# A change to a kernel

A Trainium2 kernel in raw Bass. Each change is traced through the code before it is run; then its result is given, and at the end why.

## The inputs

From the reference program:

~~~python
kernel_name = 'mk_gnn_preln_d4_gnn_r16_f1f02d'
~~~

The reference program's inputs, by name, type and shape:

~~~text
x: float32 [6250, 128]
src: int32 [100000]
dst: int32 [100000]
edge_attr_128: float32 [100000, 128]
edge_type_2: int32 [100000]
edge_type_200: int32 [100000]
L0_gnn_W1: float32 [128, 128]
L0_gnn_W2: float32 [128, 128]
L0_gnn_W3: float32 [128, 128]
L0_gnn_re_attention_weight: float32 [200]
L0_gnn_u: float32 [384]
L0_gnn_en_weight: float32 [128, 128]
L0_gnn_re_weight: float32 [128, 128]
L0_gnn_re_specific_attention: float32 [128]
L1_gnn_W: float32 [128, 128]
L1_gnn_att_src: float32 [8, 16]
L1_gnn_att_dst: float32 [8, 16]
L1_gnn_bias: float32 [128]
L2_gnn_w_self_W: float32 [128, 128]
L2_gnn_w_self_b: float32 [128]
L2_gnn_w_nei_W: float32 [128, 128]
L2_gnn_w_edge_W: float32 [128, 128]
L3_gnn_W_data: float32 [128, 128]
L3_gnn_b_data: float32 [128]
L3_gnn_W_control: float32 [128, 128]
L3_gnn_b_control: float32 [128]
L3_gnn_W_self: float32 [128, 128]
L3_gnn_b_self: float32 [128]
~~~

## The kernel

This version passes the check below. Parts that the changes do not touch are left out, as marked.

~~~python
from contextlib import ExitStack
import concourse.bass as bass
from concourse import mybir
ALU = mybir.AluOpType
ACT = mybir.ActivationFunctionType
F32 = mybir.dt.float32
BF16 = mybir.dt.bfloat16
I32 = mybir.dt.int32
AX_X = mybir.AxisListType.X
RMAX = bass.bass_isa.ReduceOp.max
RADD = bass.bass_isa.ReduceOp.add
N = 6250
D = 128
# ... lines 14 to 19 stand in the diff
WN = 256
NT0 = E // 128 + NW
NTL = (E + NW * 142) // 128
NTB = 7
# ... lines 24 to 30 stand in the diff
NC1 = NL1 // 16
LAG0 = GS + 10
LAG1 = 33
class Count:
    def __init__(self, sem):
        self.sem, self.n, self.at = sem, 0, {}
    def one(self, name=None):
        self.n += 1
        if name is not None:
            self.at[name] = self.n
        return 1
def program(nc, x, src, dst, edge_attr_128, edge_type_2, edge_type_200,
# ... lines 43 to 47 left out
    with ctx:
        def sb(name, shape, dt=F32):
            return ctx.enter_context(nc.sbuf_tensor(name, shape, dt))
        def sem(name):
            return ctx.enter_context(nc.semaphore(name))
        def dram(name, shape, dt=F32):
# ... lines 54 to 57 left out
        RA = sb("RA", [128, 6528])
        RB = sb("RB", [128, NW * 292])
        RC = sb("RC", [128, 6528])
# ... lines 61 to 78 left out
        TRI = sb("TRI", [128, 128])
        ONES = sb("ONES", [128, 128])
# ... lines 81 to 89 left out
        ST = sb("ST", [128, 640])
        SI = sb("SI", [128, 64], I32)
        RDEG = sb("RDEG", [128, NT])
        CUM0 = sb("CUM0", [128, NW])
        TWI = sb("TWI", [128, 16], I32)
        PS = [ctx.enter_context(nc.psum_tensor(f"PS{i}", [128, 512], F32)) for i in range(8)]
# ... lines 96 to 100 left out
        REC0 = dram("REC0", (NTB * 128 * 128, 1), I32)
        REC1 = dram("REC1", (E + 128, 1), I32)
        RECX = dram("RECX", (E // 16 + 1, 128), I32)
        RECA = dram("RECA", (E, 2), I32)
        RECB = dram("RECB", (E, 2), I32)
        EA = dram("EA", (E, D))
        TW0 = dram("TW0", (NTB, 128), I32)
        TW1 = dram("TW1", (NTB, 128), I32)
        TBT = dram("TBT", (NTB, 128), I32)
        KFD = dram("KFD", (128, NTB * 128))
        I3D = dram("I3D", (128, NTB * 128), I32)
        ATTD = dram("ATTD", (128, NW * WN))
        (iW1, iW2, iW3, iEN, iRE, iGW, iSS, iNE, iED, iDA, iCO, iSE) = range(12)
        s_const = sem("constants")
# ... lines 115 to 121 stand in the diff
        s_gen_get = [sem(f"gen_get{i}") for i in range(2)]
        s_gen_rows = [sem(f"gen_rows{i}") for i in range(2)]
        s_gen_rec = sem("gen_rec")
        s_v1, s_recx = sem("rec1_stored"), sem("recx_stored")
        s_tput, s_wtab = sem("tables_put"), sem("windows_load")
        s_rr, s_rl = sem("rec_rows"), sem("rec_end")
        s_put = [sem(f"scatter{i}") for i in range(8)]
# ... lines 129 to 159 left out
        s_wtr_t = sem("wtr_t")
        s_attl, s_own_t, own = sem("att_load"), sem("own_t"), Count(sem("own_v"))
# ... lines 162 to 185 stand in the diff
        RR = RC[:, 0:NTB * 128].rearrange("p (b l) -> p b l", l=128)
        RRI = RR.bitcast(I32)
        RL = RC[:, NTB * 128:NTB * 128 + 128].bitcast(I32)
        RLF = RC[:, NTB * 128 + 128:NTB * 128 + 256]
        HNF = HN[:, :, :].rearrange("p a b -> p (a b)")
        KR = [HNF[:, k * 896:(k + 1) * 896].rearrange("p (b l) -> p b l", l=128) for k in range(5)]
        DI1 = HNF[:, 5 * 896:6 * 896].bitcast(I32).rearrange("p (b l) -> p b l", l=128)
        GD = GR[:, 0:32 * 128].rearrange("p (a d) -> p a d", d=128)
        ATT = RB[:, 0:NW * WN]
        ACC = RA[:, 0:NW * WN]
        HF = HN[:, :, 0:128]
        R0 = RC[:, 0:NTB * 128].rearrange("p (b l) -> p b l", l=128)
        K0 = [RC[:, (k + 1) * 896:(k + 2) * 896].rearrange("p (b l) -> p b l", l=128) for k in range(3)]
        DI0 = RC[:, 4 * 896:5 * 896].bitcast(I32).rearrange("p (b l) -> p b l", l=128)
        TYP, KEYA = SC1, SC1
        wsel_s = RC[:, 5 * 896:5 * 896 + 2 * NREL]
        V3R, U3B = RC[:, 5376 + 512:5376 + 640], RC[:, 5376 + 640:5376 + 768]
        RET, V1B = ST[:, 500:628], RC[:, 512:640]
        PB = RB[:, 0:NW * WN]
        S0, QE = SC1, SC2
        MG, FG, ZG = ST[:, 0:80], ST[:, 80:160], ST[:, 160:240]
        GM, SW = ST[:, 240:320], ST[:, 320:352]
        MR = ST[0:1, 352:356]
# ... lines 209 to 262 left out
        ROW_PASSES = (NTL, NT0, NT0, NT0, NT0, NL1, NTL, NTL)
# ... lines 264 to 266 left out
        before = {}
        for k_ in (ATTR, SUM0, SUM0 + 1, SUM0 + 2, MEAN, TYPED):
            before[k_] = sum(ROW_PASSES[i] for i in before)
        def window(e, regs, tab, t):
            if t % 16 == 0:
                e.load(regs, tab[0:1, t:t + 16])
            return e.snap(regs[t % 16], min_val=0, max_val=NW - 1)
        block = ctx.enter_context(nc.Block())
        @block.vector
        def _(v):
# ... lines 277 to 290 stand in the diff
                v.wait_ge(c.sem, c.n)
                v.tensor_copy(tmp, tot).then_inc(c.sem, c.one())
                if padded:
                    ti = SI[:, 8:8 + nb]
                    v.wait_ge(c.sem, c.n)
                    v.tensor_scalar(ti, tot, 127.0, None, ALU.add).then_inc(c.sem, c.one())
                    v.wait_ge(c.sem, c.n)
                    v.tensor_scalar(ti, ti, 7, None, ALU.arith_shift_right).then_inc(c.sem, c.one())
                    v.wait_ge(c.sem, c.n)
                    v.tensor_copy(tmp, ti).then_inc(c.sem, c.one())
                v.wait_ge(c.sem, c.n)
                v.tensor_tensor_scan(cum, ONES[:, 0:nb], tmp, 0.0, ALU.mult, ALU.add).then_inc(c.sem, c.one())
                v.wait_ge(c.sem, c.n)
                v.tensor_tensor(tmp, cum, tmp, ALU.subtract).then_inc(c.sem, c.one())
                v.wait_ge(c.sem, c.n)
# ... lines 306 to 343 stand in the diff
            own_done(prep)
            v.tensor_tensor(v1, v1, wi, ALU.bitwise_or).then_inc(prep.sem, prep.one())
            own_done(prep)
# ... lines 347 to 388 stand in the diff
                for b in range(1, NW):
                    v.wait_ge(prep.sem, prep.n)
# ... lines 391 to 393 left out
            v.tensor_copy(tf, SI[:, 0:NTB]).then_inc(prep.sem, prep.one())
            windows(cum0, W0F)
            v.tensor_copy(CUM0[:, :], cum0).then_inc(prep.sem, prep.one())
            v.tensor_copy(TWI[:, 0:NTB], W0F).then_inc(prep.sem, prep.one("tw0"))
            tot1, nt1, cum1, st1, sh1 = (ST[:, 384 + 32 * k:384 + 32 * k + NW] for k in range(5))
            v.tensor_scalar(wi, slot(1), 8, None, ALU.arith_shift_right).then_inc(prep.sem, prep.one())
            own_done(prep)
            v.tensor_copy(wk, wi).then_inc(prep.sem, prep.one())
            v.memset(cnt1, 0.0).then_inc(prep.sem, prep.one())
# ... lines 403 to 411 stand in the diff
            v.tensor_tensor_scan(st1, ONES[:, 0:NW], tot1, 0.0, ALU.mult, ALU.add).then_inc(prep.sem, prep.one())
            own_done(prep)
            v.tensor_copy(ti, st1).then_inc(prep.sem, prep.one())
            own_done(prep)
            v.tensor_scalar(ti, ti, 4, 4, ALU.arith_shift_right, ALU.logical_shift_left).then_inc(prep.sem, prep.one())
# ... lines 417 to 420 left out
            v.tensor_tensor(nt1[:, 1:NW], st1[:, 1:NW], al1[:, 0:NW - 1], ALU.subtract).then_inc(prep.sem, prep.one())
# ... lines 422 to 424 left out
            v.tensor_scalar(ti, ti, 7, None, ALU.arith_shift_right).then_inc(prep.sem, prep.one())
# ... lines 426 to 428 left out
            v.tensor_tensor_scan(cum1, ONES[:, 0:NW], nt1, 0.0, ALU.mult, ALU.add).then_inc(prep.sem, prep.one())
# ... lines 430 to 436 left out
            v.tensor_tensor(nt1[:, 1:NW], sh1[:, 1:NW], sh1[:, 0:NW - 1], ALU.subtract).then_inc(prep.sem, prep.one())
# ... lines 438 to 447 left out
            v.tensor_scalar(BTF, BTF, float(E), None, ALU.min).then_inc(prep.sem, prep.one())
            own_done(prep)
            v.tensor_scalar(BTA, BTF, float(LAST), None, ALU.min).then_inc(prep.sem, prep.one())
# ... lines 451 to 455 left out
            v.tensor_copy(TWI[:, 8:8 + NTB], W1F).then_inc(prep.sem, prep.one())
            v.tensor_scalar(BTF, BTF, 0.0625, None, ALU.mult).then_inc(prep.sem, prep.one())
            own_done(prep)
            v.tensor_copy(SI[:, 44:44 + NTB], BTF).then_inc(prep.sem, prep.one())
            v.tensor_copy(SI[:, 52:52 + NTB], BTA).then_inc(prep.sem, prep.one("tb"))
            own_done(prep)
            def decode(di, dst_f, srci, sh, mask):
                if mask is None:
                    v.tensor_scalar(di, srci, sh, None, ALU.arith_shift_right).then_inc(prep.sem, prep.one())
                else:
                    v.tensor_scalar(di, srci, sh, mask, ALU.arith_shift_right, ALU.bitwise_and).then_inc(prep.sem, prep.one())
# ... lines 467 to 469 left out
            v.wait_ge(s_rr, 16 * NTB)
# ... lines 471 to 480 left out
            v.tensor_scalar(RL, RL, 14, None, ALU.arith_shift_right).then_inc(prep.sem, prep.one())
# ... lines 482 to 508 left out
            def wsel(t):
                if t >= 2:
                    v.wait_ge(s_wsel, t - 1)
                v.scalar_tensor_tensor(out=wsel_s[:, (t % 2) * NREL:(t % 2 + 1) * NREL], in0=IOTA[:, 0:NREL],
                                       scalar=TYP[:, t:t + 1], in1=RELB[:, :], op0=ALU.is_equal, op1=ALU.mult,
                                       accum_out=WE0[:, t:t + 1]).then_inc(s_wsel, 1)
# ... lines 515 to 522 left out
            def sum_pass(i, acc, tab, key, weighted=False, choose=False, own_terms=False):
                n, base = ROW_PASSES[i], before[i]
                for t in range(n + 2):
                    if t < n:
# ... lines 527 to 534 left out
                        if t >= 4:
                            v.wait_ge(s_mm, base + t - 3)
# ... lines 537 to 539 left out
                        else:
                            v.tensor_scalar(OH[:, t % 4, :], IOTA[:, :], key[:, t:t + 1], None,
                                            ALU.is_equal).then_inc(s_oh, 1)
                    if t >= 2:
                        k = t - 2
                        w = window(v, regs, tab, k)
                        v.wait_ge(s_mm, base + k + 1)
                        if k:
                            v.wait_ge(s_ad, base + k)
                        sl = acc[:, bass.ds(w * WN, WN)]
                        v.tensor_tensor(sl, sl, PS[k % 4][:, 0:WN], ALU.add).then_inc(s_ad, 1)
                v.wait_ge(s_ad, base + n)
# ... lines 552 to 575 left out
            v.memset(RA[:, NP:NW * WN], 0.0).then_inc(misc.sem, misc.one())
# ... lines 577 to 603 left out
            for g in range(13):
                k0, k1 = 4 * g, min(4 * g + 4, NT)
                v.wait_ge(s_hn, 26 + g + 1)
                for k in range(k0, k1):
                    if k >= 2 and k % 2 == 0:
                        v.wait_ge(s_tq, k)
                    v.scalar_tensor_tensor(out=OH[:, k % 2, 0:128], in0=HN[:, k, 0:128], scalar=1.0, in1=V3R,
                                           op0=ALU.mult, op1=ALU.mult, accum_out=HN[:, k, 128:129]).then_inc(s_tq, 1)
# ... lines 612 to 629 left out
            def score(t):
# ... lines 631 to 633 left out
                v.scalar_tensor_tensor(out=junk[:, t % 2, :], in0=IOTA[:, :], scalar=KEY0[:, t:t + 1],
                                       in1=PB[:, bass.ds(w * WN, WN)], op0=ALU.is_equal, op1=ALU.mult,
                                       accum_out=S0[:, t:t + 1]).then_inc(s_score, 1)
            def group_step(g, k):
# ... lines 638 to 654 left out
                elif k == 5:
                    v.wait_ge(soft.sem, soft.n)
                    v.tensor_reduce(GM[:, g:g + 1], QE[:, sl], AX_X, ALU.max).then_inc(s_gmax, 1)
                elif k == 6:
                    v.wait_ge(s_gmax_t, g + 1)
                    v.tensor_reduce(MR[:, g % 4:g % 4 + 1], PS[4 + g % 2][0:1, 0:128], AX_X, ALU.max).then_inc(s_gm2, 1)
# ... lines 661 to 670 left out
            for t in range(NT0 + GS + LAG0 + 4):
# ... lines 672 to 678 left out
                if 0 <= a < NT0:
                    if a >= 4:
                        v.wait_ge(s_oh0, a - 3)
                    v.tensor_scalar(OHB[:, a % 4, :], IOTAB[:, :], KEY0[:, a:a + 1], None, ALU.is_equal).then_inc(s_ohb, 1)
# ... lines 683 to 701 left out
            v.tensor_reduce(COLS[:, 12:13], ZG[:, 0:NG], AX_X, ALU.add).then_inc(fin0.sem, fin0.one("z"))
            v.tensor_scalar(RC[:, 0:NG], IOTA[:, 0:NG], float(GS), None, ALU.mult).then_inc(fin0.sem, fin0.one())
# ... lines 704 to 753 left out
            v.memset(RB[:, :], 0.0).then_inc(pre1.sem, pre1.one("sums"))
# ... lines 755 to 788 left out
            def chain_step(c, k):
                E_, G_ = ECH[c % 2], GRP[c % 3]
                fw, bw = F17[c % 2], F17[(c - 1) % 2]
                key = KEY1[0:1, 16 * c:16 * c + 1]
# ... lines 793 to 847 left out
                elif k == 18:
                    v.tensor_scalar(OHR, IOTA[0:1, :], key, None, ALU.is_equal).then_inc(chain.sem, chain.one())
                elif k == 19:
                    v.tensor_scalar(OHN, IOTA[0:1, :], key, None, ALU.not_equal).then_inc(chain.sem, chain.one(("ohr", c)))
# ... lines 852 to 867 left out
                else:
# ... lines 869 to 871 left out
                    v.tensor_copy(ST[:, 576:612], PS[7][:, 416:452]).then_inc(chain.sem, chain.one(("fac", c)))
# ... lines 873 to 891 left out
            for t in range(NL1 + LAG1 + 3):
                if t < NL1:
# ... lines 894 to 896 left out
                    v.tensor_scalar(OBR[:, t % 51, :], IOTAB[:, :], KEY1[:, t:t + 1], None, ALU.is_equal).then_inc(s_ob, 1)
# ... lines 898 to 960 left out
            v.tensor_copy(RC[:, 0:512], PS[4][:, :]).then_inc(post.sem, post.one())
            v.wait_ge(s_wtr_t, 2)
            v.tensor_copy(RC[:, 512:768], PS[5][:, 0:256]).then_inc(post.sem, post.one("wtr"))
# ... lines 964 to 1010 left out
            v.memset(RB[:, NP:NW * WN], 0.0).then_inc(post.sem, post.one())
# ... lines 1012 to 1020 left out
        def _(t_):
            def turn_four(bank, src_of, a, b, s):
                for k in range(a, b):
                    i = t_.transpose(bank[:, (k - a) * 128:(k - a + 1) * 128], src_of(k), IDENT[:, :])
# ... lines 1025 to 1035 stand in the diff
            with t_.If_ne(r_flag, 0):
                for r, nb in enumerate((16, 16, NW)):
# ... lines 1038 to 1047 stand in the diff
            t_.wait_ge(prep.sem, prep.at["rows"])
            columns(KR[3], (0, 1))
            columns(KR[4], (2, 3))
# ... lines 1051 to 1056 left out
            def sum_pass(i, own_terms=False):
                n, base = ROW_PASSES[i], before[i]
                for t in range(n):
                    if own_terms and t % 16 == 8 and t // 16 < NT:
# ... lines 1061 to 1065 left out
                        t_.matmul(PS[5][:, 0:128], RA[:, sl], WTR[0], start=True, stop=False)
                        t_.matmul(PS[5][:, 0:128], ONES[0:1, :], ROWS[0:1, 0:128], start=False, stop=True).then_inc(s_own_t, 1)
                    t_.wait_ge(s_oh, base + t + 1)
                    landed(t_, i, t)
                    if t >= 4:
                        t_.wait_ge(s_ad, base + t - 3)
# ... lines 1072 to 1118 left out
            t_.matmul(PS[5][:, 1:2], ONES[:, :], COLS[:, 8:9], start=True, stop=True).then_inc(s_misc_t, 1)
# ... lines 1120 to 1186 left out
            def chain_step(c, k):
# ... lines 1188 to 1197 left out
                elif k == 3:
                    t_.wait_ge(chain.sem, chain.at[("cf", c)])
                    t_.matmul(PS[7][:, 128:129], CFR, ONES[0:1, 0:1], start=True, stop=True).then_inc(s_ct, 1)
# ... lines 1201 to 1203 left out
                elif k == 5:
                    t_.wait_ge(chain.sem, chain.at[("cb", c)])
                    t_.matmul(PS[7][:, 384:385], CBR, ONES[0:1, 0:1], start=True, stop=True).then_inc(s_ct, 1)
# ... lines 1207 to 1272 left out
            for g in range(8):
                if g < 6:
                    neighbours(g + 1)
                if g:
                    turn_rows(3, g - 1)
                    k0, k1 = span8(g - 1)
                    for k in range(k0, k1):
# ... lines 1280 to 1282 left out
                        t_.matmul(PS[k % 4][:, 0:256], RA[:, k * 128:(k + 1) * 128], RC[:, 3 * 128:5 * 128], start=True, stop=False)
                        t_.matmul(PS[k % 4][:, 0:256], ONES[0:1, :], ROWS[0:1, 128:384], start=False, stop=True).then_inc(s_t3_t, 1)
            t_.wait_ge(s_te, 52)
            t_.wait_ge(s_t3, NT)
            for g in range(13):
# ... lines 1288 to 1290 left out
                t_.matmul(PS[4 + g % 4][:, 0:b - a], WTR[5], RA[:, a:b], start=True, stop=True).then_inc(s_self_t, 1)
            sum_pass(TYPED)
            all_added(TYPED)
            for t in range(NT):
                if t >= 4:
                    t_.wait_ge(s_out_v, t - 3)
# ... lines 1297 to 1305 stand in the diff
                a_.dma_start(COLS[:, k:k + 1], u[k * 128:(k + 1) * 128].rearrange("(p k) -> p k", k=1)).then_inc(s_par, 16)
            a_.dma_start(COLS[:, 3:4], re_att.rearrange("(p k) -> p k", k=1)).then_inc(s_par, 16)
# ... lines 1308 to 1311 left out
            for k, b in enumerate((w_self_b, b_data, b_control, b_self)):
# ... lines 1313 to 1317 left out
            def turned(i, g, to, free=None):
                k0, k1 = span8(g)
                for a, b in fours(k0, k1):
                    q = a // 4
                    a_.wait_ge(s_tr, 13 * i + q + 1)
                    a_.activation(to[:, a * 128:b * 128], PS[6 + q % 2][:, 0:(b - a) * 128], ACT.Relu).then_inc(s_te, 1)
            def relu_rows(i, g):
# ... lines 1325 to 1331 stand in the diff
                if g:
                    turned(0, g - 1, ACC)
                    relu_rows(0, g - 1)
            for layer in range(3):
# ... lines 1336 to 1341 left out
                for g in range(13):
                    a, b = 512 * g, min(512 * g + 512, NW * WN)
# ... lines 1344 to 1346 left out
            for g in range(13):
                a, b = 512 * g, min(512 * g + 512, NW * WN)
                a_.wait_ge(s_pb_t, g + 1)
                a_.activation(PB[:, a:b], PS[g % 4][:, 0:b - a], ACT.Copy).then_inc(s_pb, 1)
            for t in range(NT0 + GS + LAG0 + 4):
                g, r = divmod(t - GS - 8, GS)
                if r == 0 and 0 <= g < NG:
# ... lines 1354 to 1358 left out
                    a_.activation(S0[:, sl], QE[:, sl], ACT.Exp, accum_out=ZG[:, g:g + 1]).then_inc(s_exp, 1)
# ... lines 1360 to 1456 left out
        def _(p):
            def affine(t_, op, fill, pattern, cm, base):
                p.affine_select(out=t_, in_=t_, compare_op=op, fill=fill, base=base, pattern=pattern,
                                channel_multiplier=cm).then_inc(s_const, 1)
            p.memset(IDENT[:, :], 0.0).then_inc(s_const, 1)
            p.memset(TRI[:, :], 0.0).then_inc(s_const, 1)
            p.memset(ONES[:, :], 1.0).then_inc(s_const, 1)
            p.memset(BD[:, :], 1.0).then_inc(s_const, 1)
            p.wait_ge(s_const, 4)
            affine(IDENT[:, :], ALU.not_equal, 1.0, [[-1, 128]], 1, 0)
            affine(TRI[:, :], ALU.is_ge, 1.0, [[-1, 128]], 1, 0)
            affine(BD[:, :], ALU.is_ge, 0.0, [[-16, 8]], 1, 0)
            p.wait_ge(s_const, 7)
            affine(BD[:, :], ALU.is_ge, 0.0, [[16, 8]], -1, 15)
            p.iota(IOI[:, :], pattern=[[1, WN]], base=0, channel_multiplier=0).then_inc(s_const, 1)
            p.iota(SI[:, 0:NTB], pattern=[[128, NTB]], base=0, channel_multiplier=1).then_inc(s_const, 1)
            p.wait_ge(s_const, 9)
            p.tensor_copy(IOTA[:, :], IOI[:, :]).then_inc(s_const, 1)
            p.tensor_copy(IOTAB[:, :], IOI[:, :]).then_inc(s_const, 1)
            p.tensor_copy(IDENTB[:, :], IDENT[:, :]).then_inc(s_const, 1)
            p.memset(XS[:, NT - 1, :], 0.0).then_inc(s_const, 1)
# ... lines 1478 to 1485 stand in the diff
            with p.If_ne(r_flag, 0):
                p.iota(EID, pattern=[[1, EC]], base=0, channel_multiplier=EC).then_inc(s_gen_iota, 1)
                for r in range(3):
                    p.wait_ge(gen.sem, gen.at[f"pos{r}"])
                    for c in range(EC):
                        p.indirect_dma_start(BUFS[r % 2], bass.IndirectOffsetOnAxis(ap=GPI[:, c:c + 1], axis=0), VP[:, c, :],
                                             None).then_inc(s_gen_put, 16)
                p.wait_ge(gen.sem, gen.at["sorted"])
                for b in range(EC // 8):
# ... lines 1495 to 1497 left out
                    for k in range(8):
                        c = b * 8 + k
                        p.indirect_dma_start(GROWS[:, h * 8 + k, :], None, edge_attr_128,
# ... lines 1501 to 1523 stand in the diff
                for t in range(n):
                    if t >= 16:
                        p.wait_ge(s_mm, base + t - 15)
                    p.indirect_dma_start(GD[:, t % 16, :], None, table,
                                         bass.IndirectOffsetOnAxis(ap=idx[:, t:t + 1], axis=0)).then_inc(s_ring[t % 16], 16)
# ... lines 1529 to 1533 left out
            for t in range(NT0):
# ... lines 1535 to 1540 left out
                p.indirect_dma_start(RG0[:, s, :], None, TABQ,
                                     bass.IndirectOffsetOnAxis(ap=IDX0[:, t:t + 1], axis=0)).then_inc(s_ring[t % 16], 16)
            p.wait_ge(fin0.sem, fin0.at["z"])
            p.partition_all_reduce(COLS[:, 13:14], COLS[:, 12:13], 128, RADD).then_inc(s_fin_p, 1)
            p.wait_ge(s_tabg, 16 * 7)
            p.wait_ge(pre1.sem, pre1.at["sums"])
            for t in range(NL1):
# ... lines 1548 to 1551 left out
                p.indirect_dma_start(rows_of(t)[:, 0:136], None, TABG,
                                     bass.IndirectOffsetOnAxis(ap=IDX1[:, t:t + 1], axis=0)).then_inc(s_ring[t % 16], 16)
# ... lines 1554 to 1563 left out
            p.wait_ge(s_tabm[1], 16 * 3)
            p.wait_ge(s_i3l, 16)
# ... lines 1566 to 1575 stand in the diff
            s_.wait_ge(s_const, 16)
            for b in range(NTB):
                s_.dma_start(REC0[b * 16384:(b + 1) * 16384, :].rearrange("(p l) o -> p (l o)", l=128),
# ... lines 1579 to 1590 stand in the diff
                s_.wait_ge(gen.sem, gen.at["sorted"])
                s_.dma_start(REC1[0:E, :].rearrange("(p c) o -> p (c o)", c=EC), GKI).then_inc(s_gen_rec, 16)
                for b in range(EC // 8):
                    h = b % 2
                    s_.wait_ge(s_gen_get[h], 128 * (b // 2 + 1))
                    s_.dma_start(EA.rearrange("(p c) d -> p c d", c=EC)[:, b * 8:b * 8 + 8, :],
                                 GROWS[:, h * 8:h * 8 + 8, :]).then_inc(s_gen_rows[h], 16)
# ... lines 1598 to 1605 stand in the diff
            s_.dma_start(TW0.rearrange("b p -> p b"), TWI[:, 0:NTB], allow_slow_non_contiguous=True).then_inc(s_tput, 16)
            s_.wait_ge(s_tput, 16)
            s_.dma_start(WTAB0[0:1, :], TW0.rearrange("b p -> (b p)").rearrange("(a n) -> a n", a=1)).then_inc(s_wtab, 16)
            s_.wait_ge(prep.sem, prep.at["tb"])
            s_.dma_start(TW1.rearrange("b p -> p b"), TWI[:, 8:8 + NTB], allow_slow_non_contiguous=True).then_inc(s_tput, 16)
            s_.dma_start(TBT.rearrange("b p -> p b"), SI[:, 52:52 + NTB], allow_slow_non_contiguous=True).then_inc(s_tput, 16)
            s_.wait_ge(s_tput, 48)
            s_.dma_start(WTAB1[0:1, :], TW1.rearrange("b p -> (b p)").rearrange("(a n) -> a n", a=1)).then_inc(s_wtab, 16)
            s_.dma_start(RL, REC1[LAST:E, :].rearrange("(a l) o -> a (l o)", a=1).to_broadcast([128, 128])).then_inc(s_rl, 16)
# ... lines 1615 to 1619 left out
            with s_.If_eq(r_flag, 0):
                for t in range(NTL):
# ... lines 1622 to 1628 left out
                    s_.dma_start(GD[:, t % 16, :], edge_attr_128[bass.ds(b, 128), :]).then_inc(s_land[t % 8], 16)
            with s_.Else():
                for t in range(NTL):
# ... lines 1632 to 1638 left out
                    s_.dma_start(GD[:, t % 16, :], EA[bass.ds(b, 128), :]).then_inc(s_land[t % 8], 16)
            s_.wait_ge(s_ad, NTL)
            s_.dma_start(ATTD, ATT).then_inc(s_attd, 16)
            def put_rows(table, src_v, k0, k1, s):
                s_.dma_start(table.rearrange("(t p) d -> p t d", p=128)[:, k0:k1, :], src_v[:, k0:k1, :]).then_inc(s, 16)
# ... lines 1644 to 1651 stand in the diff
                    k0, k1 = span8(g)
                    s_.wait_ge(s_hn, 13 * layer + (k1 - 1) // 4 + 1)
# ... lines 1654 to 1700 left out
    for i, (shape, dtype) in enumerate(_OUTS):
# ... lines 1702 to 1706 left out
~~~

## The check

Each version is built for the chip and then run in the instruction-level simulator with its race detector on. The run must end, and the outputs must be finite and agree with the reference within bounds. A version can fail by a data race, a semaphore race, a deadlock, NaN or inf, wrong values, a read of memory that it has not written, or a refusal by the build. The simulator fills memory that was never written with NaN and refuses most reads of bytes that still belong to an earlier tile.

## Change 1, to the kernel above

~~~diff
--- before.py
+++ after.py
@@ -14,6 +14,11 @@
 E = 100000
 NREL = 200
 EP, EC = 125, 800
+SCOL = 782
+TAILC = E - 127 * SCOL
+CUT = 96
+DUMP = 7 * 16384 - 1
+FAR = 255 << 8
 NT = 49
 NP = NT * 128
 NW = 25
@@ -24,7 +29,7 @@
 BIG = 1.0e30
 PAD = 256 << 21
 LAST = E - 128
-SC_FIRST = 96
+SC_BRANCH, SC_FIRST = 88, 130
 GS = 11
 NG = -(-NT0 // GS)
 NL1 = 816
@@ -115,7 +120,7 @@
         s_src, s_dst, s_next, s_types = sem("src"), sem("dst"), sem("dst_next"), sem("types")
         s_x, s_par, s_pad = sem("x"), sem("params"), sem("pads")
         prep = Count(sem("prep_v"))
-        s_prep_t, s_flag = sem("prep_t"), sem("flag_max")
+        s_prep_t = sem("prep_t")
         s_join = sem("join")
         gen = Count(sem("gen_v"))
         s_gen_iota, s_gen_t, s_gen_load, s_gen_put = sem("gen_iota"), sem("gen_t"), sem("gen_load"), sem("gen_put")
@@ -162,24 +167,28 @@
         s_n3_t, s_n3, s_t3_t, s_t3 = sem("nei_t"), Count(sem("nei_v")), sem("tab3_t"), sem("tab3_a")
         s_bs, s_i3l, s_self_t, s_self = sem("b_self"), sem("i3_load"), sem("self_t"), sem("self_a")
         s_out_t, s_out_v, s_out = sem("out_t"), sem("out_v"), sem("out_put")
-        def edges(ap):
-            return ap.rearrange("(p c) -> p c", c=EC)
+        def load_edges(e, to, ap, s):
+            e.dma_start(to[0:127, :], ap[0:127 * SCOL].rearrange("(p c) -> p c", c=SCOL)).then_inc(s, 16)
+            e.dma_start(to[127:128, 0:TAILC], ap[127 * SCOL:E].rearrange("(p c) -> p c", p=1)).then_inc(s, 16)
         def slot(k, dt=I32):
-            v = RA[0:EP, k * EC:(k + 1) * EC]
+            v = RA[:, k * EC:k * EC + SCOL]
             return v if dt is F32 else v.bitcast(dt)
         def slotb(k, dt=I32):
-            v = RC[0:EP, k * EC:(k + 1) * EC]
+            v = RC[:, k * EC:k * EC + SCOL]
             return v if dt is F32 else v.bitcast(dt)
         work2 = RING[:, 0:6, :].rearrange("p a b -> p (a b)")[:, 0:EC]
         ringf = RING[:, 6:34, :].rearrange("p a b -> p (a b)")
         def rs(k):
+            return ringf[:, k * EC:k * EC + SCOL]
+        def rsg(k):
             return ringf[0:EP, k * EC:(k + 1) * EC]
         posi0, v0, v1 = slotb(4), slotb(5), slot(4)
         FLG = SI[:, 41:42]
+        FIRST = RB[:, 0:NW * CUT]
         BUFS = [RECA, RECB]
-        EID = rs(4).bitcast(I32)
+        EID = rsg(4).bitcast(I32)
         VP = RB[0:EP, 0:2 * EC].bitcast(I32).rearrange("p (c k) -> p c k", k=2)
-        GKI, GPI = rs(3).bitcast(I32), RB[0:EP, 4 * EC:5 * EC].bitcast(I32)
+        GKI, GPI = rsg(3).bitcast(I32), RB[0:EP, 4 * EC:5 * EC].bitcast(I32)
         GROWS = RB[0:EP, 5 * EC:5 * EC + 16 * 128].rearrange("p (a d) -> p a d", d=128)
         tf = ST[:, 320:327]
         cnt1 = ST[:, 352:352 + NW]
@@ -277,14 +286,15 @@
             def own_done(c):
                 if c.n:
                     v.wait_ge(c.sem, c.n)
-            def place(c, key, nb, padded, msk, scn, pos, posi, work, name, t_sem, t_val):
+            def place(c, key, nb, padded, msk, scn, pos, posi, work, name, t_sem, t_val, first=None):
+                ep, ec = key.shape
                 cnt, offs, tmp, tot = (work[:, 32 * k:32 * k + nb] for k in range(4))
                 cum = work[:, 128:128 + nb]
                 v.memset(work[:, :], 0.0).then_inc(c.sem, c.one())
                 for b in range(nb):
                     v.wait_ge(c.sem, c.n)
                     v.tensor_scalar(msk[b % 2], key, float(b), None, ALU.is_equal, ALU.add,
-                                    accum_out=cnt[0:EP, b:b + 1]).then_inc(c.sem, c.one())
+                                    accum_out=cnt[0:ep, b:b + 1]).then_inc(c.sem, c.one())
                 c.at[name + "_counted"] = c.n
                 v.wait_ge(t_sem, t_val + 2)
                 v.tensor_copy(tot, PS[1][:, 0:nb]).then_inc(c.sem, c.one())
@@ -306,38 +316,54 @@
                 v.tensor_scalar(tmp, tmp, 128.0 if padded else 1.0, -1.0, ALU.mult, ALU.add).then_inc(c.sem, c.one())
                 v.wait_ge(c.sem, c.n)
                 v.tensor_tensor(offs, tmp, PS[0][:, 0:nb], ALU.add).then_inc(c.sem, c.one())
+                cut = CUT if first else 0
+                if first:
+                    for b in range(nb):
+                        m, q = msk[b % 2].bitcast(I32)[:, 0:cut], FIRST[:, b * cut:(b + 1) * cut]
+                        v.wait_ge(c.sem, c.n)
+                        v.tensor_scalar(m, key[:, 0:cut], float(b), None, ALU.is_equal).then_inc(c.sem, c.one())
+                        v.wait_ge(c.sem, c.n)
+                        v.tensor_tensor_scan(q, work2[0:ep, 0:cut], m, offs[0:ep, b:b + 1], ALU.mult, ALU.add).then_inc(c.sem, c.one())
+                        v.wait_ge(c.sem, c.n)
+                        v.copy_predicated(pos[:, 0:cut], m, q).then_inc(c.sem, c.one())
+                    v.wait_ge(c.sem, c.n)
+                    v.tensor_copy(posi[:, 0:cut], pos[:, 0:cut]).then_inc(c.sem, c.one(first))
                 for b in range(nb):
-                    m = msk[b % 2].bitcast(I32)
+                    m = msk[b % 2].bitcast(I32)[:, cut:ec]
+                    start = FIRST[:, (b + 1) * cut - 1:(b + 1) * cut] if first else offs[0:ep, b:b + 1]
                     v.wait_ge(c.sem, c.n)
-                    v.tensor_scalar(m, key, float(b), None, ALU.is_equal).then_inc(c.sem, c.one())
+                    v.tensor_scalar(m, key[:, cut:ec], float(b), None, ALU.is_equal).then_inc(c.sem, c.one())
                     v.wait_ge(c.sem, c.n)
-                    v.tensor_tensor_scan(scn, work2[0:EP, :], m, offs[0:EP, b:b + 1], ALU.mult,
-                                         ALU.add).then_inc(c.sem, c.one())
+                    v.tensor_tensor_scan(scn[:, cut:ec], work2[0:ep, cut:ec], m, start, ALU.mult, ALU.add).then_inc(c.sem, c.one())
                     v.wait_ge(c.sem, c.n)
-                    v.copy_predicated(pos, m, scn).then_inc(c.sem, c.one())
+                    v.copy_predicated(pos[:, cut:ec], m, scn[:, cut:ec]).then_inc(c.sem, c.one())
                 v.wait_ge(c.sem, c.n)
-                v.tensor_copy(posi, pos).then_inc(c.sem, c.one(name))
+                v.tensor_copy(posi[:, cut:ec], pos[:, cut:ec]).then_inc(c.sem, c.one(name))
                 return cum
             wk, wscan, pos0, wi = rs(0), rs(1), rs(2), slotb(3)
             msk = [slotb(1, F32), slotb(2, F32)]
+            v.memset(RA[96:128, 0:4 * EC].bitcast(I32).rearrange("p (k c) -> p k c", c=EC)[:, :, TAILC:SCOL],
+                     FAR).then_inc(prep.sem, prep.one())
+            v.memset(slotb(0)[96:128, TAILC - 1:SCOL], FAR).then_inc(prep.sem, prep.one("tails"))
+            v.memset(work2, 1.0).then_inc(prep.sem, prep.one())
+            v.memset(pos0, float(DUMP)).then_inc(prep.sem, prep.one())
+            v.wait_ge(s_src, 32)
+            own_done(prep)
+            v.tensor_scalar(wi, slot(0), 8, None, ALU.arith_shift_right).then_inc(prep.sem, prep.one())
+            own_done(prep)
+            v.tensor_copy(wk, wi).then_inc(prep.sem, prep.one())
+            v.tensor_scalar(v0, slot(0), 255, 21, ALU.bitwise_and, ALU.logical_shift_left).then_inc(prep.sem, prep.one())
+            v.wait_ge(s_dst, 32)
+            own_done(prep)
+            v.tensor_scalar(wi, slot(1), 8, None, ALU.logical_shift_left).then_inc(prep.sem, prep.one())
+            own_done(prep)
+            v.tensor_tensor(v0, v0, wi, ALU.bitwise_or).then_inc(prep.sem, prep.one())
+            v.wait_ge(s_types, 64)
+            own_done(prep)
+            v.tensor_tensor(v0, v0, slot(2), ALU.bitwise_or).then_inc(prep.sem, prep.one("v0"))
             v.wait_ge(s_const, 16)
-            v.memset(work2, 1.0).then_inc(prep.sem, prep.one())
-            v.wait_ge(s_src, 16)
-            v.tensor_scalar(wi, slot(0), 8, None, ALU.arith_shift_right).then_inc(prep.sem, prep.one())
-            own_done(prep)
-            v.tensor_copy(wk, wi).then_inc(prep.sem, prep.one())
-            v.memset(pos0, 0.0).then_inc(prep.sem, prep.one())
-            own_done(prep)
-            cum0 = place(prep, wk, NW, True, msk, wscan, pos0, posi0, ST[:, 0:160], "pos", s_prep_t, 0)
-            own_done(prep)
-            v.tensor_scalar(v0, slot(0), 255, 21, ALU.bitwise_and, ALU.logical_shift_left).then_inc(prep.sem, prep.one())
-            v.wait_ge(s_dst, 16)
-            v.tensor_scalar(wi, slot(1), 8, None, ALU.logical_shift_left).then_inc(prep.sem, prep.one())
-            own_done(prep)
-            v.tensor_tensor(v0, v0, wi, ALU.bitwise_or).then_inc(prep.sem, prep.one())
-            v.wait_ge(s_types, 32)
-            own_done(prep)
-            v.tensor_tensor(v0, v0, slot(2), ALU.bitwise_or).then_inc(prep.sem, prep.one("v0"))
+            own_done(prep)
+            cum0 = place(prep, wk, NW, True, msk, wscan, pos0, posi0, ST[:, 0:160], "pos", s_prep_t, 0, first="pos_first")
             own_done(prep)
             v.tensor_scalar(wi, slot(3), 0.0, None, ALU.not_equal).then_inc(prep.sem, prep.one())
             v.tensor_scalar(v1, slot(1), 14, None, ALU.logical_shift_left).then_inc(prep.sem, prep.one())
@@ -347,42 +373,42 @@
             v.tensor_scalar(wi, slot(0), 1, None, ALU.logical_shift_left).then_inc(prep.sem, prep.one())
             own_done(prep)
             v.tensor_tensor(v1, v1, wi, ALU.bitwise_or).then_inc(prep.sem, prep.one("v1"))
-            v.wait_ge(s_next, 48)
+            v.wait_ge(s_next, 32)
             own_done(prep)
             v.tensor_tensor(wi, slotb(0), slot(1), ALU.is_lt).then_inc(prep.sem, prep.one())
-            v.memset(ST[:, 620:621], 0.0).then_inc(prep.sem, prep.one())
-            own_done(prep)
-            v.tensor_reduce(ST[0:EP, 620:621], wi, AX_X, ALU.max).then_inc(prep.sem, prep.one("flag_max"))
-            v.wait_ge(s_flag, 1)
-            v.tensor_copy(FLG, ST[:, 621:622]).then_inc(prep.sem, prep.one("flag"))
+            own_done(prep)
+            v.tensor_reduce(ST[:, 620:621], wi, AX_X, ALU.max).then_inc(prep.sem, prep.one("flag_max"))
+            v.wait_ge(s_prep_t, 3)
+            v.tensor_copy(FLG, PS[3][:, 0:1]).then_inc(prep.sem, prep.one("flag"))
             own_done(prep)
             r_flag = v.alloc_register("flag_v")
             v.load([r_flag], FLG[0:1, 0:1])
             with v.If_ne(r_flag, 0):
                 g_msk = [RB[0:EP, 2 * EC:3 * EC], RB[0:EP, 3 * EC:4 * EC]]
                 v.wait_ge(s_gen_iota, 1)
-                v.tensor_copy(VP[:, :, 0], v1).then_inc(gen.sem, gen.one())
+                v.wait_ge(s_gen_load, 16)
+                v.tensor_copy(VP[:, :, 0], GKI).then_inc(gen.sem, gen.one())
                 v.tensor_copy(VP[:, :, 1], EID).then_inc(gen.sem, gen.one("vp"))
                 for r, (sh, nb) in enumerate(((14, 16), (18, 16), (22, NW))):
                     if r:
-                        v.wait_ge(s_gen_load, 16 * r)
+                        v.wait_ge(s_gen_load, 16 * r + 16)
                     own_done(gen)
                     v.tensor_scalar(GKI, VP[:, :, 0], sh, None, ALU.arith_shift_right).then_inc(gen.sem, gen.one())
                     if nb == 16:
                         own_done(gen)
                         v.tensor_scalar(GKI, GKI, 15, None, ALU.bitwise_and).then_inc(gen.sem, gen.one())
                     own_done(gen)
-                    v.tensor_copy(rs(0), GKI).then_inc(gen.sem, gen.one())
-                    v.memset(rs(2), 0.0).then_inc(gen.sem, gen.one())
+                    v.tensor_copy(rsg(0), GKI).then_inc(gen.sem, gen.one())
+                    v.memset(rsg(2), 0.0).then_inc(gen.sem, gen.one())
                     own_done(gen)
-                    place(gen, rs(0), nb, False, g_msk, rs(1), rs(2), GPI, ST[:, 160:320], f"pos{r}", s_gen_t, 2 * r)
-                v.wait_ge(s_gen_load, 48)
+                    place(gen, rsg(0), nb, False, g_msk, rsg(1), rsg(2), GPI, ST[:, 160:320], f"pos{r}", s_gen_t, 2 * r)
+                v.wait_ge(s_gen_load, 64)
                 own_done(gen)
                 v.tensor_copy(GKI, VP[:, :, 0]).then_inc(gen.sem, gen.one())
                 v.tensor_copy(GPI, VP[:, :, 1]).then_inc(gen.sem, gen.one("sorted"))
                 own_done(gen)
-            v.sem_inc(s_join, 1)
-            v.wait_ge(s_join, 4)
+                v.sem_inc(s_join, 1)
+                v.wait_ge(s_join, 4)
             W0F, W1F = ST[:, 328:335], ST[:, 336:343]
             def windows(cum, wout):
                 v.memset(wout, 0.0).then_inc(prep.sem, prep.one())
@@ -403,9 +429,9 @@
             for b in range(NW):
                 v.wait_ge(prep.sem, prep.n)
                 v.tensor_scalar(msk[0], wk, float(b), None, ALU.is_equal, ALU.add,
-                                accum_out=cnt1[0:EP, b:b + 1]).then_inc(prep.sem, prep.one())
+                                accum_out=cnt1[:, b:b + 1]).then_inc(prep.sem, prep.one())
             prep.at["cnt1"] = prep.n
-            v.wait_ge(s_prep_t, 3)
+            v.wait_ge(s_prep_t, 4)
             v.tensor_copy(tot1, PS[2][:, 0:NW]).then_inc(prep.sem, prep.one())
             ti, al1 = SI[:, 8:8 + NW], ST[:, 592:592 + NW]
             own_done(prep)
@@ -1025,11 +1051,14 @@
                     if k == b - 1:
                         i.then_inc(s, 1)
             def totals(counts, s):
-                t_.matmul(PS[0][:, 0:counts.shape[1]], TRI[0:EP, :], counts, start=True, stop=True).then_inc(s, 1)
-                t_.matmul(PS[1][:, 0:counts.shape[1]], ONES[0:EP, :], counts, start=True, stop=True).then_inc(s, 1)
+                ep, nb = counts.shape
+                t_.matmul(PS[0][:, 0:nb], TRI[0:ep, :], counts, start=True, stop=True).then_inc(s, 1)
+                t_.matmul(PS[1][:, 0:nb], ONES[0:ep, :], counts, start=True, stop=True).then_inc(s, 1)
             t_.wait_ge(s_const, 16)
             t_.wait_ge(prep.sem, prep.at["pos_counted"])
-            totals(ST[0:EP, 0:NW], s_prep_t)
+            totals(ST[:, 0:NW], s_prep_t)
+            t_.wait_ge(prep.sem, prep.at["flag_max"])
+            t_.matmul(PS[3][:, 0:1], ONES[:, :], ST[:, 620:621], start=True, stop=True).then_inc(s_prep_t, 1)
             t_.wait_ge(prep.sem, prep.at["flag"])
             r_flag = t_.alloc_register("flag_t")
             t_.load([r_flag], FLG[0:1, 0:1])
@@ -1038,10 +1067,10 @@
                     t_.wait_ge(gen.sem, gen.at[f"pos{r}_counted"])
                     totals(ST[0:EP, 160:160 + nb], s_gen_t)
                 t_.wait_ge(s_gen_t, 6)
-            t_.sem_inc(s_join, 1)
-            t_.wait_ge(s_join, 4)
+                t_.sem_inc(s_join, 1)
+                t_.wait_ge(s_join, 4)
             t_.wait_ge(prep.sem, prep.at["cnt1"])
-            t_.matmul(PS[2][:, 0:NW], ONES[0:EP, :], cnt1[0:EP, :], start=True, stop=True).then_inc(s_prep_t, 1)
+            t_.matmul(PS[2][:, 0:NW], ONES[:, :], cnt1[:, :], start=True, stop=True).then_inc(s_prep_t, 1)
             def columns(rows, banks):
                 for half, (a, b) in enumerate(((0, 4), (4, NTB))):
                     turn_four(PS[banks[half]], lambda k: rows[:, k, :], a, b, s_col_t)
@@ -1297,9 +1326,9 @@
                 t_.transpose(PS[t % 4][:, 0:128], AG[:, t * 128:(t + 1) * 128], IDENT[:, :]).then_inc(s_out_t, 1)
         @block.scalar
         def _(a_):
-            a_.dma_start(slotb(0)[0:124, :], dst[1:1 + 124 * EC].rearrange("(p c) -> p c", c=EC)).then_inc(s_next, 16)
-            a_.dma_start(slotb(0)[124:125, 0:EC - 1], dst[1 + 124 * EC:E].rearrange("(p c) -> p c", p=1)).then_inc(s_next, 16)
-            a_.dma_start(slotb(0)[124:125, EC - 1:EC], dst[E - 1:E].rearrange("(p c) -> p c", p=1)).then_inc(s_next, 16)
+            a_.wait_ge(prep.sem, prep.at["tails"])
+            a_.dma_start(slotb(0)[0:127, :], dst[1:1 + 127 * SCOL].rearrange("(p c) -> p c", c=SCOL)).then_inc(s_next, 16)
+            a_.dma_start(slotb(0)[127:128, 0:TAILC - 1], dst[1 + 127 * SCOL:E].rearrange("(p c) -> p c", p=1)).then_inc(s_next, 16)
             for i, w in enumerate((W1, W2, W3, en_w, re_w, gW, w_self_W, w_nei_W, w_edge_W, W_data, W_control, W_self)):
                 a_.dma_start(WT[:, i, :], w).then_inc(s_par, 16)
             for k in range(3):
@@ -1325,7 +1354,7 @@
                 k0, k1 = span8(g)
                 a_.wait_ge(s_tr, 13 * i + (k1 - 1) // 4 + 1)
                 a_.activation(HN[:, k0:k1, 0:128], HN[:, k0:k1, 0:128], ACT.Relu).then_inc(s_rel, 1)
-            a_.wait_ge(s_v1, 16)
+            a_.wait_ge(s_v1, 32)
             for g in range(8):
                 if g < 7:
                     root(0, g)
@@ -1478,8 +1507,15 @@
             p.memset(SC2[:, :].bitcast(I32), PAD).then_inc(s_const, 1)
             p.wait_ge(s_const, 15)
             p.memset(SC2[0:1, 128:256].bitcast(I32), 8191 << 14).then_inc(s_const, 1)
-            p.wait_ge(prep.sem, prep.at["flag_max"])
-            p.partition_all_reduce(ST[:, 621:622], ST[:, 620:621], 128, RMAX).then_inc(s_flag, 1)
+            def scatter(c):
+                if c >= 8:
+                    p.wait_ge(s_put[c % 8], 16 * (c // 8))
+                p.indirect_dma_start(REC0, bass.IndirectOffsetOnAxis(ap=posi0[:, c:c + 1], axis=0), v0[:, c:c + 1],
+                                     None).then_inc(s_put[c % 8], 16)
+            p.wait_ge(prep.sem, prep.at["pos_first"])
+            p.wait_ge(s_pad, 16 * (NTB + 1))
+            for c in range(SC_BRANCH):
+                scatter(c)
             p.wait_ge(prep.sem, prep.at["flag"])
             r_flag = p.alloc_register("flag_p")
             p.load([r_flag], FLG[0:1, 0:1])
@@ -1501,23 +1537,18 @@
                                              bass.IndirectOffsetOnAxis(ap=GPI[:, c:c + 1], axis=0)).then_inc(s_gen_get[h], 16)
                 p.wait_ge(s_gen_rows[0], 16 * (EC // 16))
                 p.wait_ge(s_gen_rows[1], 16 * (EC // 16))
-            p.sem_inc(s_join, 1)
-            p.wait_ge(s_join, 4)
-            def scatter(c):
-                if c >= 8:
-                    p.wait_ge(s_put[c % 8], 16 * (c // 8))
-                p.indirect_dma_start(REC0, bass.IndirectOffsetOnAxis(ap=posi0[:, c:c + 1], axis=0), v0[:, c:c + 1],
-                                     None).then_inc(s_put[c % 8], 16)
-            p.wait_ge(prep.sem, prep.at["v0"])
-            p.wait_ge(s_pad, 16 * (NTB + 1))
-            for c in range(SC_FIRST):
+                p.sem_inc(s_join, 1)
+                p.wait_ge(s_join, 4)
+            for c in range(SC_BRANCH, SC_FIRST):
+                if c == CUT:
+                    p.wait_ge(prep.sem, prep.at["pos"])
                 scatter(c)
             p.wait_ge(s_recx, 16)
             p.wait_ge(prep.sem, prep.at["tb"])
             for b in range(NTB):
                 p.indirect_dma_start(RRI[:, b, :], None, RECX,
                                      bass.IndirectOffsetOnAxis(ap=SI[:, 44 + b:45 + b], axis=0)).then_inc(s_rr, 16)
-            for c in range(SC_FIRST, EC):
+            for c in range(SC_FIRST, SCOL):
                 scatter(c)
             def gathers(i, table, idx):
                 n, base = ROW_PASSES[i], before[i]
@@ -1566,10 +1597,11 @@
             gathers(TYPED, TAB3, IDX0)
         @block.sync
         def _(s_):
-            s_.dma_start(slot(0), edges(src)).then_inc(s_src, 16)
-            s_.dma_start(slot(1), edges(dst)).then_inc(s_dst, 16)
-            s_.dma_start(slot(2), edges(edge_type_200)).then_inc(s_types, 16)
-            s_.dma_start(slot(3), edges(edge_type_2)).then_inc(s_types, 16)
+            s_.wait_ge(prep.sem, prep.at["tails"])
+            load_edges(s_, slot(0), src, s_src)
+            load_edges(s_, slot(1), dst, s_dst)
+            load_edges(s_, slot(2), edge_type_200, s_types)
+            load_edges(s_, slot(3), edge_type_2, s_types)
             s_.dma_start(XS[:, 0:NT - 1, :], x[0:48 * 128, :].rearrange("(t p) d -> p t d", p=128)).then_inc(s_x, 16)
             s_.wait_ge(s_const, 14)
             s_.dma_start(XS[0:N - 48 * 128, NT - 1, :], x[48 * 128:N, :]).then_inc(s_x, 16)
@@ -1579,12 +1611,14 @@
                              SC2[:, 256:384].bitcast(I32)).then_inc(s_pad, 16)
             s_.dma_start(REC1[E:E + 128, :].rearrange("(a l) o -> a (l o)", a=1), SC2[0:1, 128:256].bitcast(I32)).then_inc(s_pad, 16)
             s_.wait_ge(prep.sem, prep.at["v1"])
-            s_.dma_start(REC1[0:E, :].rearrange("(p c) o -> p (c o)", c=EC), v1).then_inc(s_v1, 16)
+            s_.dma_start(REC1[0:127 * SCOL, :].rearrange("(p c) o -> p (c o)", c=SCOL), v1[0:127, :]).then_inc(s_v1, 16)
+            s_.dma_start(REC1[127 * SCOL:E, :].rearrange("(p c) o -> p (c o)", p=1), v1[127:128, 0:TAILC]).then_inc(s_v1, 16)
             s_.wait_ge(prep.sem, prep.at["flag"])
-            s_.wait_ge(s_v1, 16)
+            s_.wait_ge(s_v1, 32)
             r_flag = s_.alloc_register("flag_s")
             s_.load([r_flag], FLG[0:1, 0:1])
             with s_.If_ne(r_flag, 0):
+                s_.dma_start(GKI, REC1[0:E, :].rearrange("(p c) o -> p (c o)", c=EC)).then_inc(s_gen_load, 16)
                 for r in range(3):
                     s_.wait_ge(s_gen_put, 16 * EC * (r + 1))
                     s_.dma_start(VP, BUFS[r % 2].rearrange("(p c) k -> p c k", c=EC)).then_inc(s_gen_load, 16)
@@ -1598,8 +1632,8 @@
                 s_.wait_ge(s_gen_rows[0], 16 * (EC // 16))
                 s_.wait_ge(s_gen_rows[1], 16 * (EC // 16))
                 s_.wait_ge(s_gen_rec, 16)
-            s_.sem_inc(s_join, 1)
-            s_.wait_ge(s_join, 4)
+                s_.sem_inc(s_join, 1)
+                s_.wait_ge(s_join, 4)
             s_.wait_ge(s_pad, 16 * (NTB + 1))
             s_.dma_start(RECX, bass.AP(REC1.tensor, 0, [[16, E // 16 + 1], [1, 128]])).then_inc(s_recx, 16)
             s_.wait_ge(prep.sem, prep.at["tw0"])
@@ -1644,8 +1678,8 @@
             for g in range(7):
                 s_.wait_ge(s_rel, g + 1)
                 put_rows(TAB[0], HF, *span8(g), s_tab[0])
-            for r in s_put:
-                s_.wait_ge(r, 16 * (EC // 8))
+            for i, r in enumerate(s_put):
+                s_.wait_ge(r, 16 * ((SCOL - i + 7) // 8))
             s_.dma_start(R0.bitcast(I32), REC0.rearrange("(b p l) o -> p b (l o)", p=128, l=128)).then_inc(s_rec0, 16)
             for layer in range(2):
                 for g in range(7):
~~~

### Trace

1. The hunks in order.
   - Constants: SCOL=782, TAILC=100000-99314=686, CUT=96, DUMP=114687, FAR=65280; SC_BRANCH=88, SC_FIRST=130.
   - `s_flag` goes.
   - `load_edges`; `slot`, `slotb` and `rs` become [128,782], `rsg` keeps [125,800], and `FIRST`=RB[:,0:2400].
   - `place` takes its shape from the key and gains an early part over columns 0:96.
   - Vector prep: tail memsets, v0 before `place`, the flag through PS[3], the sort branch reading `GKI`, the join moved inside the branch.
   - `cnt1` on 128 rows, `s_prep_t` 4.
   - Tensor: `totals` on `ep` rows, a flag matmul.
   - Scalar: two loads of next-dst, `s_v1` 32.
   - Pool: 88 scatters before the branch, 42 after it, then the rest to 782.
   - Sync: loads after "tails", a split REC1 store, a GKI load, new final `s_put` counts.

2. Load coverage. Rows 0..126 take 127*782=99314 edges, and row 127 takes 686. The memset writes FAR to RA[96:128] columns 686:782 of slots 0..3, and the second writes RC[96:128, 685:782]. Sync and scalar wait for `prep.at["tails"]`=2 before their DMAs overwrite rows 96..126. Next-dst for row 127 is dst[99315:100000], 685 elements, and column 685 holds FAR. Every byte of the four slots is written. Partition start 96 with 32 rows stays inside one quadrant.

3. Load counts. Two DMAs each give `s_src` 32, `s_dst` 32, `s_next` 32, and four give `s_types` 64. Each wait is for the full total, so the Trainium skill's DMA page warning about two DMAs sharing one semaphore does not bite: a full total needs every engine's increment. `s_v1` is likewise 32 in sync and scalar.

4. Does anything before `v.wait_ge(s_const, 16)` need a constant? The early lines are memsets, shifts with immediates, a copy to `wk`, and ors of `v0` with `wi` and slot(2). `ONES` is first read inside `place`, after that wait. The `wi` reuse is guarded: `tensor_copy(wk, wi)` is followed by `own_done(prep)` before `wi` takes slot(1)<<8. Closed.

5. The early part of `place`, b=0: m = key[:,0:96]==0 in msk[0]; q = FIRST[:,0:96] scans from offs[:,0:1]; `copy_predicated(pos[:, 0:cut], m, q)`. b=12 uses FIRST[:,1152:1248] and b=24 uses FIRST[:,2304:2400]. Each step waits for `c.n`. The second part starts from FIRST[:,(b+1)*96-1], the last scan value of the same window, so numbering continues without a gap or repeat. With no `first`, cut=0 and `start` is offs, as before. `work2` is 800 wide, so both 782 and 800 fit.

6. Padding edges. Key 65280>>8=255 matches none of 25 windows, so counts ignore it and `pos` keeps 114687. REC0 has 7*16384=114688 rows, so the index is in bounds. That slot is row 895, column 127 of the 128-wide rows; NT0=781+25=806 and no window pass reads row 895. A value stored there is finite and unused in the printed passes.

7. Do the dump writes race? Column c>=686 has one entry (row 127) at DUMP, so no index repeats within one DMA. Across DMAs, c=686 and c=687 use `s_put[6]` and `s_put[7]`, and only c-8 is waited for, so writes to element 114687 can overlap in flight. Nothing orders them. The result does not depend on which lands, since row 895 is unused. Whether the detector compares data-dependent addresses is not shown. The eight-deep scatters to the same tensor exist already with distinct addresses, so a detector working by whole tensor would have had to accept them. This stays an open risk.

8. Pool reads against vector writes. The first scatters wait for "pos_first", which follows the v0 computation, and read posi0 columns 0..87. Vector then writes posi0[:,96:782] only. At c==96, inside range(88,130), pool waits for "pos". Columns 88..95 were already complete. v0 is RC[:,4000:4782] and posi0 RC[:,3200:3982]; the masks (800:1582, 1600:2382) and `wi` (2400:3182) do not touch them.

9. Pads before scatters: `p.wait_ge(s_pad, 16 * (NTB + 1))` precedes scatter 0. Sync issues the pad DMAs before it waits for "v1", and needs only `s_const` and "tails", so there is no cycle. Pool finishes its constants before "pos_first".

10. The flag. is_lt in the tail gives 65280<65280 false, and column 685 of row 127 gives 65280<dst false. Tensor waits for "flag_max" and sums with ONES into PS[3][:,0:1], the third `s_prep_t` increment; vector waits for 3 and copies to FLG. A nonzero sum means unsorted, as a maximum did. Later `cnt1` becomes increment 4 and its wait is 4. Bank 3 is next used by `columns(KR[4], (2, 3))`, after "rows". Vector may read PSUM; the fp32 matmul writes PSUM. Closed.

11. Join removed when the flag is 0. What did it order?
   - Vector reading slot(1) for `cnt1` against scalar writing ACC over RA: `turned` waits for `s_tr` from tensor, and tensor still passes `prep.at["cnt1"]` in program order first.
   - v1 in RA being stored: scalar waits for `s_v1` 32.
   - FLG at SI column 41: the printed SI writes are 8:33, 44:51, 52:59 and 0:7, none at 41.
   - RR gathers into RC[:,0:896]: pool waits for "tb", after vector's last use of slotb(0) and msk[0] in the count.
   - REC1 before RECX: sync has already waited for `s_v1` 32.
   All four parties of the join sit in the nonzero branch together, so 4 is reached there.

12. Sort branch. Sync loads GKI from REC1 after `s_v1`, `s_gen_load` 16; vector waits for 16 before copying to VP. Rounds 1 and 2 wait for 32 and 48, and the end for 64; sync issues 1+3 loads. VP and g_msk overwrite FIRST in RB after vector's own waits. rsg(3) and rsg(4) are ringf 2400:4000, apart from rs(0..2). The gen shapes are 125x800 throughout, and `totals` takes 125 rows from the slice. v0 and posi0 stay untouched while the 88 scatters drain.

13. REC1 order: the stores put edge p*782+c at its own flat index, so the (p c) view with 800 columns reads it in edge order. Tail columns of v1 are not stored. FAR<<14 is 255<<22, below 2^31.

14. Final scatter counts: c<782 on semaphore i has (782-i+7)//8. i=0 gives 98, i=5 gives 784//8=98, i=6 gives 97, i=7 gives 97; 6*98+2*97=782. This matches. Any other wait on `s_put` would be in omitted lines.

15. Weighing. No count, coverage or ordering fault is found in the printed code. The riskiest new access is the repeated write to REC0[114687]; it is unordered but its row is never used, and only an address-exact detector would object. The next riskiest is pool reading posi0 while vector still writes it, closed by the "pos_first" and c==CUT waits. The forecast is a pass, with the race at DUMP as the main alternative.

Verdict before the run: it passes the check (chance of passing: 77 in 100).

### Result

The version failed with a data race.

~~~text
RaceCondition: Single-core race (core 0)
WRITE(REC0) without proper synchronization with prior op WRITE(REC0) that updates scatter6 to 1376, but this WRITE only waited on scatter6 >= 1360. Both are SDMA packets (numbered per (queue, engine) ring, over the whole run, in the order their producers registered them): prior is packet #693 on SWDGE queue 0 (qPoolDynamic) engine 15; current is packet #694 on SWDGE queue 0 (qPoolDynamic) engine 15: same ring (engine 15), but no packet from #693 up to (not including) #694 carries DMB or WB, and a bit on the later packet itself orders nothing before it. Remedy: DMB or WB on the earlier packet ( [cut]
Prior Instruction I-180462 :  PL DMACopy out=[dt.int32@REC0_set:[[1, 114688], [1, 1]]] in=[dt.int32@RC_set+4686:[[6528, 128], [1, 1]], dt.int32@RC_set+3886:[[6528, 128], [1, 1]], R[Pool_last_index_180460]] queue=qPoolDynamic mode=Copy oob_is_err=True cce_op=AluOpType.bypass single_packet=False ant_dge_precooked=False  update:S[scatter6]+=16
Current Instruction I-180466 :  PL DMACopy out=[dt.int32@REC0_set:[[1, 114688], [1, 1]]] in=[dt.int32@RC_set+4687:[[6528, 128], [1, 1]], dt.int32@RC_set+3887:[[6528, 128], [1, 1]], R[Pool_last_index_180464]] queue=qPoolDynamic mode=Copy oob_is_err=True cce_op=AluOpType.bypass single_packet=False ant_dge_precooked=False  update:S[scatter7]+=16
~~~

## Trying a fix

Trace step 7 found this fault. RC columns 4686 and 4687 are `v0` columns 686 and 687; row 127 sends both to `DUMP`. The wait on scatter6 reached 1360, column 678, while column 686 raises it to 1376. From `TAILC` on, row 127 need not be scattered; the patch leaves it out.

~~~diff
--- before.py
+++ after.py
@@ -1511,5 +1511,6 @@
                 if c >= 8:
                     p.wait_ge(s_put[c % 8], 16 * (c // 8))
-                p.indirect_dma_start(REC0, bass.IndirectOffsetOnAxis(ap=posi0[:, c:c + 1], axis=0), v0[:, c:c + 1],
+                ep = 128 if c < TAILC else 127
+                p.indirect_dma_start(REC0, bass.IndirectOffsetOnAxis(ap=posi0[0:ep, c:c + 1], axis=0), v0[0:ep, c:c + 1],
                                      None).then_inc(s_put[c % 8], 16)
             p.wait_ge(prep.sem, prep.at["pos_first"])
~~~

Columns 0..685 still scatter 128 real edges each, and columns 686..781 scatter 127, which makes 100000 with distinct positions. Element 114687 then receives only its pad, completed before the first scatter. Each DMA still raises its semaphore by 16, so the final totals stand. Partial partitions are not new, since the kernel before the change scattered 125 rows. The remaining risk is a later race that this one hid, perhaps from the removed join. Chance of passing: 84 in 100.

The patched version passed the check.

The run confirms the cause: with row 127 left out from column 686 on, the check passes; the patched version was not run on a chip. The patch cures the fault, since no two scatters name one element any longer. It gives up neither the overlap nor a part of the change, and merely leaves the `DUMP` fill unused by any scatter. Waiting for each earlier scatter from `TAILC` on would also serve, at the cost of overlap.

## Why change 1 failed

With no barrier bit on the earlier packet, two DMA writes to one element are not ordered by their ring; a wait for the first one's full increment before the second is issued orders them. The message applies this within one ring, and the Trainium skill's DMA page agrees. Before the change, 125*800=100000 left no padding entries, so every scattered entry had its own position.

On a chip (not run) the harm is likely nil: the dump lies in row 895, while `NT0` is 806 and real records stay below 103168, so only the checker objects.

The trace in hindsight. Step 7 found the exact pair and wrote "Nothing orders them", then set against it that row 895 is unused and left it as an open risk. The check as stated fails a version by a data race, whatever the values, so harmlessness could not close the question.

The step also left open whether the detector compares data-dependent addresses. Its own observation narrowed that. Up to eight scatters in flight to one tensor pass in the first kernel, which a whole-tensor detector would reject. What remained was a detector that sees the indexed addresses, which objects to two writes at 114687, or one that does not compare such scatters at all. Nothing in the printed code favoured the second, and the runs show the first.

Step 15 repeated the fault by ranking this access riskiest and still forecasting a pass. Its statement that no ordering fault is found is false, since step 7 had found one. The arithmetic of steps 6 and 14 holds on recount. The patched version keeps the moved join, the flag through `PS[3]` and the early scatters, and this check accepted them.

To carry over. When a change pads an indirect scatter with a common dump index, check whether scatters in flight together can carry that index. Two unordered writes to one element are a race to this checker even if nobody uses the element.
